# A change to a kernel

A Trainium2 kernel in Tile for eight cores. Each change is traced through the code before it is run; then its result is given, and at the end why.

## The inputs

From the reference program:

~~~python
kernel_name = 'mk_prb_d1_jaxref_r8_8176f8'
~~~

The reference program's inputs, by name, type and shape, before any split over the cores:

~~~text
L0_attn_h: bfloat16 [4, 512, 128]
L0_attn_Wq: bfloat16 [128, 1024]
L0_attn_Wk: bfloat16 [128, 1024]
L0_attn_Wv: bfloat16 [128, 1024]
L0_attn_Wo: bfloat16 [1024, 128]
L0_attn_gamma: bfloat16 [128]
L0_attn_beta: bfloat16 [128]
L0_ffn_router_w: bfloat16 [8, 128]
L0_ffn_gate_w: bfloat16 [8, 128, 256]
L0_ffn_gate_b: bfloat16 [8, 256]
L0_ffn_up_w: bfloat16 [8, 128, 256]
L0_ffn_up_b: bfloat16 [8, 256]
L0_ffn_down_w: bfloat16 [8, 256, 128]
L0_ffn_down_b: bfloat16 [8, 128]
~~~

## The kernel

This version passes the check below.

~~~python
import math
from concourse import bass, mybir
from concourse.libnrt import (
    PhysicalAddress,
    get_dma_mask_from_physical,
    logical_to_physical_core_id,
)
FP32 = mybir.dt.float32
BF16 = mybir.dt.bfloat16
U32 = mybir.dt.uint32
ACT = mybir.ActivationFunctionType
OP = mybir.AluOpType
AX = mybir.AxisListType
CORES = 8
P = 128
D = 128
NH = 8
DH = 64
TOK = 512
NE = 8
LN_EPS = 1e-5
WARM = 8
SUM_MAX = 2.0**60
SUM_MIN = 2.0**-60
L = D - 1
EVAC = (3, 5, 6, 7)
MANUAL = {mybir.EngineType.PE, mybir.EngineType.DVE, mybir.EngineType.Activation}
SCALE = 1.0 / math.sqrt(DH)
def input_shard_spec():
    return {
        "L0_attn_h": (("core_a", "core_b"), None, None),
    }
def _peer(arm, rank):
    logical = arm.logical - arm.logical % CORES + rank
    phys = logical_to_physical_core_id(logical, arm.node_id_4, trn_type="TRN2")
    return PhysicalAddress.from_phys(phys), get_dma_mask_from_physical(arm.pa.phys, phys)
def kernel(tc, ins, outs):
    from contextlib import ExitStack
    nc = tc.nc
    h = ins["L0_attn_h"]
    out = outs[0]
    groups = [list(range(CORES))]
    with ExitStack() as ctx:
        cp = ctx.enter_context(tc.sbuf_pool(name="const", bufs=1))
        fp = ctx.enter_context(tc.sbuf_pool(name="fall", bufs=2))
        wp = ctx.enter_context(tc.sbuf_pool(name="work", bufs=NE))
        dp = ctx.enter_context(tc.tile_pool(name="dram", bufs=1, space=bass.MemoryType.DRAM))
        sm = ctx.enter_context(tc.psum_pool(name="sm", bufs=2))
        scores_pool = ExitStack()
        big = scores_pool.enter_context(tc.psum_pool(name="big", bufs=3))
        x = cp.tile([P, 4, D], BF16, name="x")
        nc.sync.dma_start(
            out=x[:].rearrange("p (f n) d -> p f (n d)", n=2),
            in_=h[0, :, :].rearrange("(f p n) d -> p f (n d)", f=2, n=2),
        )
        wk = cp.tile([P, 512], BF16, name="wk")
        wq = cp.tile([P, 512], BF16, name="wq")
        wv = cp.tile([P, 512], BF16, name="wv")
        wo = cp.tile([P, 4, D], BF16, name="wo")
        hs = nc.sync.partition_id() % 2
        nc.sync.dma_start(out=wk[:], in_=ins["L0_attn_Wk"][:, bass.ds(hs * 512, 512)])
        nc.sync.dma_start(out=wq[:], in_=ins["L0_attn_Wq"][:, bass.ds(hs * 512, 512)])
        nc.sync.dma_start(out=wv[:], in_=ins["L0_attn_Wv"][:, bass.ds(hs * 512, 512)])
        rw = cp.tile([NE, D], BF16, name="rw")
        nc.sync.dma_start(out=rw[:], in_=ins["L0_ffn_router_w"][:, :])
        gw = cp.tile([P, NE, 256], BF16, name="gw")
        uw = cp.tile([P, NE, 256], BF16, name="uw")
        dw = cp.tile([P, NE, 2, D], BF16, name="dw")
        db = cp.tile([P, D], BF16, name="db")
        gam = cp.tile([P, D], BF16, name="gam")
        nc.sync.dma_start(out=wo[:], in_=ins["L0_attn_Wo"][bass.ds(hs * 512, 512), :].rearrange("(c p) d -> p c d", p=P))
        last = cp.tile([P, 2, NE, 256], BF16, name="last")
        for k, (w, n) in enumerate(((gw, "gate"), (uw, "up"))):
            nc.sync.dma_start(out=w[0:L, :, :], in_=ins[f"L0_ffn_{n}_w"][:, 0:L, :].rearrange("e d f -> d e f"))
            nc.sync.dma_start(out=w[L:D, :, :], in_=ins[f"L0_ffn_{n}_b"][:, :].unsqueeze(0))
        for k, n in enumerate(("gate", "up")):
            row = ins[f"L0_ffn_{n}_w"][:, L : L + 1, :].rearrange("e o f -> o e f")
            nc.sync.dma_start(out=last[0:L, k, :, :], in_=row.to_broadcast([L, NE, 256]))
        nc.sync.dma_start(out=dw[:], in_=ins["L0_ffn_down_w"].rearrange("e (p c) d -> p e c d", c=2))
        nc.sync.dma_start(out=gam[:], in_=ins["L0_attn_gamma"][:].partition_broadcast(P))
        nc.scalar.preload_act_table_set("natural_log_exp_and_others")
        with tc.manual_schedule(engines={mybir.EngineType.DVE}):
            ident = cp.tile([P, P], BF16, name="ident")
            nc.vector.memset(ident[:], 0.0)
            ones = cp.tile([P, TOK], BF16, name="ones")
            nc.vector.memset(ones[:], 1.0)
            eps = cp.tile([P, 1], FP32, name="eps")
            nc.vector.memset(eps[:], LN_EPS)
            mhalf = cp.tile([P, 2], FP32, name="mhalf")
            nc.vector.memset(mhalf[:], -0.5)
            hv = nc.vector.partition_id() % 2
        identf = cp.tile([P, P], FP32, name="identf")
        nc.gpsimd.affine_select(
            out=ident[:], in_=ident[:], compare_op=OP.not_equal, fill=1.0, base=0,
            pattern=[[-1, P]], channel_multiplier=1,
        )
        nc.gpsimd.memset(db[:], 0.0)
        nc.sync.dma_start(out=db[32:33, :], in_=ins["L0_attn_beta"][:].unsqueeze(0))
        xb = cp.tile([P, 256], BF16, name="xb")
        nc.sync.dma_start(out=xb[L:D, :], in_=ones[0:1, 0:256])
        nc.sync.dma_start(out=db[0:NE, :], in_=ins["L0_ffn_down_b"][:, :])
        hp = nc.gpsimd.partition_id() % 2
        vaug = cp.tile([P, 4, NH, DH + 1], BF16, name="vaug")
        iota = cp.tile([P, 2, NE], FP32, name="iota")
        recv = cp.tile([P, CORES, 2 * D], BF16, name="recv")
        prcv = cp.tile([P, 2 * D + 2], BF16, name="prcv")
        warm = big.tile([P, 2, TOK], FP32, name="big")
        for _ in range(WARM):
            nc.tensor.matmul(warm[:, 0, :], lhsT=ones[:, 0:P], rhs=ones[:], start=True, stop=True)
        xf = x[:].rearrange("p t d -> p (t d)")
        def tile_of(t):
            first = hv * 256 if t < 2 else 256 - hv * 256
            return xf[:, bass.ds(first + (t % 2) * D, D)]
        st = cp.tile([P, 4, 6], FP32, name="st")
        mv = cp.tile([P, 4, 3], FP32, name="mv")
        xn = cp.tile([P, 4, D], BF16, name="xn")
        xnT = cp.tile([P, TOK], BF16, name="xnT")
        rwT = cp.tile([P, NE], BF16, name="rwT")
        xT = cp.tile([P, 256], BF16, name="xT")
        xo = cp.tile([P, 2, D], BF16, name="xo")
        raw = cp.tile([P, 3, NE], FP32, name="raw")
        hident = cp.tile([P, P], BF16, name="hident")
        qT = cp.tile([P, 4, TOK], BF16, name="qT")
        kT = cp.tile([P, 4, TOK], BF16, name="kT")
        nc.gpsimd.tensor_copy(xo[:], x[:, bass.ds(hp * 2, 2), :])
        with tc.manual_schedule(engines=MANUAL):
            for hf in range(2):
                ts = slice(2 * hf, 2 * hf + 2)
                for t in (2 * hf, 2 * hf + 1):
                    nc.vector.bn_stats(st[:, t, :], tile_of(t))
                for t in (2 * hf, 2 * hf + 1):
                    nc.vector.bn_aggr(mv[:, t, 0:2], st[:, t, :])
                nc.scalar.activation(mv[:, ts, 2], mv[:, ts, 1], ACT.Ln, bias=eps[:, 0:1])
                nc.scalar.activation(mv[:, ts, 2], mv[:, ts, 2], ACT.Exp, scale=-0.5)
            for t in range(4):
                nc.vector.tensor_scalar(
                    xn[:, t, :], tile_of(t), mv[:, t, 0:1], mv[:, t, 2:3], OP.subtract, OP.mult
                )
            for hf in range(2):
                pt = sm.tile([P, 256], BF16, name="sm")
                for k, t in enumerate((2 * hf, 2 * hf + 1)):
                    nc.tensor.transpose(pt[:, k * P : (k + 1) * P], xn[:, t, :], ident[:])
                if hf == 0:
                    nc.scalar.copy(xnT[:, hf * 256 : (hf + 1) * 256], pt[:])
                else:
                    nc.vector.tensor_copy(xnT[:, hf * 256 : (hf + 1) * 256], pt[:])
            for i, (w, dst, hf) in enumerate(((wk, kT, 0), (wq, qT, 0), (wq, qT, 1), (wk, kT, 1))):
                cols = slice(hf * 256, hf * 256 + 256)
                quarter = big.tile([P, 2, TOK], FP32, name="big")[:, 0, 0:256] if i == 0 else sm.tile([P, 256], FP32, name="sm")[:]
                nc.tensor.matmul(quarter, lhsT=w[:, 0:P], rhs=xnT[:, cols], start=True, stop=True)
                if i == 0:
                    nc.scalar.copy(dst[:, 0, cols], quarter)
                else:
                    nc.vector.tensor_copy(dst[:, 0, cols], quarter)
                if i == 1:
                    prt = warm[:, 1, :].bitcast(BF16)[:, 0 : 256 + NE]
                    nc.tensor.transpose(prt[:, 256 : 256 + NE], rw[:], ident[0:NE, 0:NE])
                    for t in range(2):
                        nc.tensor.transpose(prt[:, t * P : (t + 1) * P], xo[:, t, :], ident[:])
                    nc.vector.tensor_copy(rwT[:], prt[:, 256 : 256 + NE])
                    nc.vector.tensor_copy(xT[:], prt[:, 0:256])
        mvo = mv[:, 0:2, :]
        xnTo = xnT[:, 0:256]
        nc.gpsimd.tensor_copy(identf[:], ident[:])
        nc.gpsimd.memset(vaug[:, :, :, DH : DH + 1], 1.0)
        for e in range(NE):
            nc.gpsimd.memset(iota[:, :, e], float(e))
        nc.gpsimd.tensor_scalar(hident[:], ident[:], 0.5, None, OP.mult)
        nc.gpsimd.memset(recv[:].bitcast(FP32), 0.0)
        lg = cp.tile([P, 2, NE], FP32, name="lg")
        top = cp.tile([P, 2, 8], FP32, name="top")
        idx = cp.tile([P, 2, 8], U32, name="idx")
        idxf = cp.tile([P, 2, 2], FP32, name="idxf")
        ex = cp.tile([P, 2, NE], FP32, name="ex")
        zs = cp.tile([P, 2], FP32, name="zs")
        m0 = cp.tile([P, 2, NE], FP32, name="m0")
        m1 = cp.tile([P, 2, NE], FP32, name="m1")
        pe = cp.tile([P, 2, NE], FP32, name="pe")
        ss = cp.tile([P, 2], FP32, name="ss")
        peT = cp.tile([P, 256], BF16, name="peT")
        nc.gpsimd.memset(peT[:], 0.0)
        nc.gpsimd.memset(peT[32:33, :], 1.0)
        pdr = dp.tile([NE, 256], BF16, name="pdr")
        pbc = cp.tile([P, NE, 256], BF16, name="pbc")
        xnp = cp.tile([P, NE, 256], BF16, name="xnp")
        def bc(ap):
            return ap.unsqueeze(2).to_broadcast([P, 2, NE])
        def router_logits():
            pl = warm[:, 0, 0 : 3 * NE].rearrange("p (n e) -> p n e", n=3)
            nc.tensor.matmul(pl[:, 2, :], lhsT=ones[:, 0:P], rhs=rwT[:], start=True, stop=True)
            for t in range(2):
                nc.tensor.matmul(
                    pl[:, t, :], lhsT=xT[:, t * P : (t + 1) * P], rhs=rwT[:], start=True, stop=True
                )
            nc.vector.tensor_copy(raw[:], pl)
        def router_top():
            nc.gpsimd.tensor_tensor(m0[:], raw[:, 2:3, :].to_broadcast([P, 2, NE]), bc(mvo[:, :, 0]), OP.mult)
            nc.gpsimd.tensor_tensor(lg[:], raw[:, 0:2, :], m0[:], OP.subtract)
            for t in range(2):
                nc.vector.max(top[:, t, :], lg[:, t, :])
            for t in range(2):
                nc.vector.max_index(idx[:, t, :], top[:, t, :], lg[:, t, :])
        def router_mask():
            nc.vector.tensor_copy(idxf[:], idx[:, :, 0:2])
            nc.vector.tensor_tensor(m0[:], iota[:], idxf[:, :, 0:1].to_broadcast([P, 2, NE]), OP.is_equal)
            nc.vector.tensor_tensor(m1[:], iota[:], idxf[:, :, 1:2].to_broadcast([P, 2, NE]), OP.is_equal)
            nc.gpsimd.tensor_tensor(lg[:], lg[:], bc(top[:, :, 0]), OP.subtract)
            nc.gpsimd.tensor_tensor(lg[:], lg[:], bc(mvo[:, :, 2]), OP.mult)
            nc.gpsimd.tensor_tensor(m0[:], m0[:], m1[:], OP.add)
        def router_exp():
            nc.scalar.activation(ex[:], lg[:], ACT.Exp)
        def router_probs():
            nc.gpsimd.tensor_tensor(pe[:], ex[:], m0[:], OP.mult)
            nc.vector.reduce_sum(zs[:], ex[:], axis=AX.X)
            nc.vector.reduce_sum(ss[:], pe[:], axis=AX.X)
        def router_scale():
            nc.vector.scalar_tensor_tensor(ss[:], zs[:], 1e-9, ss[:], OP.mult, OP.add)
            nc.vector.reciprocal(ss[:], ss[:])
            nc.gpsimd.tensor_tensor(pe[:], pe[:], bc(ss[:]), OP.mult)
        def router_spread():
            ppt = sm.tile([NE, 256], FP32, name="sm")
            for t in range(2):
                nc.tensor.transpose(ppt[:, t * P : (t + 1) * P], pe[:, t, :], identf[:])
            nc.vector.tensor_copy(peT[0:NE, :], ppt[:])
            nc.sync.dma_start(out=pdr[:], in_=peT[0:NE, :])
            for q in range(2):
                es = slice(q * 4, q * 4 + 4)
                nc.sync.dma_start(
                    out=pbc[:, es, :].rearrange("p e t -> p (e t)"),
                    in_=pdr[es, :].rearrange("e t -> (e t)").partition_broadcast(P),
                )
            nc.gpsimd.tensor_copy(xb[0:L, :], xnT[0:L, 0:256])
            for e in range(NE):
                nc.gpsimd.tensor_tensor(uw[0:L, e, :], uw[0:L, e, :], last[0:L, 1, e, :], OP.subtract)
            for e in range(NE):
                nc.gpsimd.tensor_tensor(xnp[:, e, :], xb[:], pbc[:, e, :], OP.mult)
        at = cp.tile([P, 4, NH * DH], BF16, name="at")
        atT = cp.tile([P, 4, TOK], BF16, name="atT")
        rinv = cp.tile([P, NH, 4], FP32, name="rinv")
        pts = [cp.tile([P, 4, 2, TOK], BF16, name=f"pt{c}") for c in range(4)]
        def scores_half(hf):
            ps = big.tile([P, 2, 2, 256], FP32, name="big")
            cols = slice(hf * 256, hf * 256 + 256)
            for jc in range(2):
                for k in range(2):
                    r = slice(k * DH, (k + 1) * DH)
                    nc.tensor.matmul(
                        ps[:, k, jc, :], lhsT=kT[r, 0, jc * P : (jc + 1) * P], rhs=qT[r, 0, cols],
                        start=True, stop=True,
                    )
            nc.scalar.activation(
                pts[0][:, 0:2, :, cols].rearrange("p j k i -> p k j i"), ps[:], ACT.Exp, scale=SCALE
            )
        def project(w, dst, c):
            pq = sm.tile([P, TOK], FP32, name="sm")
            nc.tensor.matmul(pq[:], lhsT=w[:, c * P : (c + 1) * P], rhs=xnT[:], start=True, stop=True)
            nc.vector.tensor_copy(dst[:, c, :], pq[:])
        def vproj(t):
            pv = sm.tile([P, TOK], FP32, name="sm")
            nc.tensor.matmul(pv[:], lhsT=xnT[:, t * P : (t + 1) * P], rhs=wv[:], start=True, stop=True)
            nc.vector.tensor_copy(vaug[:, t, :, 0:DH], pv[:].rearrange("p (n d) -> p n d", n=NH))
        def scores(c, jc):
            ps = big.tile([P, 2, TOK], FP32, name="big")
            for k in range(2):
                r = slice(k * DH, (k + 1) * DH)
                nc.tensor.matmul(
                    ps[:, k, :], lhsT=kT[r, c, jc * P : (jc + 1) * P], rhs=qT[r, c, :],
                    start=True, stop=True,
                )
            nc.scalar.activation(pts[c][:, jc, :, :], ps[:], ACT.Exp, scale=SCALE)
        pos = {}
        def pvmul(n, jcs=range(4)):
            c, k = divmod(n, 2)
            if 0 in jcs:
                pos[n] = sm.tile([P, 4, DH + 1], FP32, name="sm")
            po = pos[n]
            for jc in jcs:
                for it in range(4):
                    nc.tensor.matmul(
                        po[:, it, :], lhsT=pts[c][:, jc, k, it * P : (it + 1) * P], rhs=vaug[:, jc, n, :],
                        start=jc == 0 and it == 0, stop=jc == 3 and it == 3,
                    )
            if 3 in jcs:
                nc.vector.reciprocal(rinv[:, n, :], po[:, :, DH])
                nc.vector.tensor_mul(
                    at[:, :, n * DH : (n + 1) * DH], po[:, :, 0:DH],
                    rinv[:, n, :].unsqueeze(2).to_broadcast([P, 4, DH]),
                )
        def turn(c, pa=None):
            if pa is None:
                pa = sm.tile([P, TOK], BF16, name="sm")[:] if c == 0 else bank.tile([P, TOK], BF16, name="bank")[:]
            for it in range(4):
                nc.tensor.transpose(pa[:, it * P : (it + 1) * P], at[:, it, c * P : (c + 1) * P], ident[:])
            nc.vector.tensor_copy(atT[:, c, :], pa)
        hT = cp.tile([P, NE, 2, 256], BF16, name="hT")
        sgs, pus = {}, {}
        def gate_weights(q):
            es = slice(2 * q, 2 * q + 2)
            nc.vector.tensor_tensor(gw[0:L, es, :], gw[0:L, es, :], last[0:L, 0, es, :], OP.subtract)
        def gate(e):
            pg = bank.tile([P, 2, 256], FP32, name="bank")
            for c in range(2):
                nc.tensor.matmul(pg[:, c, :], lhsT=gw[:, e, c::2], rhs=xb[:], start=True, stop=True)
            sg = wp.tile([P, 2, 256], BF16, name="sg")
            nc.scalar.activation(sg[:], pg[:], ACT.Silu)
            sgs[e] = sg
        def first_gates():
            pg = big.tile([P, 2, TOK], FP32, name="big")
            for e in range(2):
                for c in range(2):
                    nc.tensor.matmul(
                        pg[:, e, c * 256 : (c + 1) * 256], lhsT=gw[:, e, c::2], rhs=xb[:], start=True, stop=True
                    )
            sg = wp.tile([P, 2, 2, 256], BF16, name="sg2")
            nc.scalar.activation(sg[:].rearrange("p e c t -> p e (c t)"), pg[:], ACT.Silu)
            for e in range(2):
                sgs[e] = sg[:, e, :, :]
        def up(e):
            pu = bank.tile([P, 2, 256], FP32, name="bank")
            for c in range(2):
                nc.tensor.matmul(pu[:, c, :], lhsT=uw[:, e, c::2], rhs=xnp[:, e, :], start=True, stop=True)
            pus[e] = pu
        def evac(e):
            su = wp.tile([P, 2, 256], BF16, name="su")
            nc.scalar.copy(su[:], pus[e][:])
            pus[e] = su
        def hidden(e, toks=slice(0, 256)):
            nc.vector.tensor_mul(hT[:, e, :, toks], pus[e][:, :, toks], sgs[e][:, :, toks])
        def down(e, ts=range(2)):
            for t in ts:
                for c in range(2):
                    nc.tensor.matmul(
                        pd[t], lhsT=hT[:, e, c, t * P : (t + 1) * P], rhs=dw[:, e, c, :],
                        start=False, stop=(e == NE - 1 and c == 1),
                    )
        good = cp.tile([P, 2], BF16, name="good")
        ext = cp.tile([P, 2], FP32, name="ext")
        flag = cp.tile([1, 1], U32, name="flag")
        def check_sums():
            sums = rinv[:].rearrange("p n t -> p (n t)")
            nc.vector.tensor_reduce(ext[:, 0:1], sums, axis=AX.X, op=OP.max)
            nc.vector.tensor_reduce(ext[:, 1:2], sums, axis=AX.X, op=OP.min)
            nc.vector.tensor_scalar(ext[:, 0:1], ext[:, 0:1], 1.0 / SUM_MIN, None, OP.is_le)
            nc.vector.scalar_tensor_tensor(
                good[:], ext[:, 1:2].to_broadcast([P, 2]), 1.0 / SUM_MAX, ext[:, 0:1].to_broadcast([P, 2]),
                OP.is_ge, OP.mult,
            )
        def count_sums():
            pc = bank.tile([P, 2], FP32, name="bank")
            nc.tensor.matmul(pc[:], lhsT=ones[:, 0:P], rhs=good[:], start=True, stop=True)
            nc.vector.tensor_copy(psend[:, 2 * D : 2 * D + 2], pc[:])
        psend = cp.tile([P, 2 * D + 2], BF16, name="psend")
        y = cp.tile([P, 2, D], FP32, name="y")
        with tc.manual_schedule(engines=MANUAL | {mybir.EngineType.Pool}):
            scores_half(0)
            router_logits()
            project(wk, kT, 1)
            scores_half(1)
            project(wq, qT, 1)
            scores(0, 2)
            vproj(0)
            router_top()
            scores(0, 3)
            vproj(1)
            router_mask()
            scores(1, 0)
            router_exp()
            project(wk, kT, 2)
            scores(1, 1)
            project(wq, qT, 2)
            scores(1, 2)
            vproj(2)
            vproj(3)
            router_probs()
            scores(1, 3)
            scores(2, 0)
            router_scale()
            pvmul(0)
            project(wk, kT, 3)
            scores(2, 1)
            router_spread()
            scores(2, 2)
            project(wq, qT, 3)
            pvmul(1)
            gate_weights(0)
            scores(2, 3)
            scores(3, 0)
            pvmul(2)
            gate_weights(1)
            pvmul(3)
            gate_weights(2)
            scores(3, 1)
            scores(3, 2)
            turn(0)
            gate_weights(3)
            scores(3, 3)
            nc.scalar.preload_act_table_set("silu_and_others")
            pvmul(4)
            first_gates()
            pvmul(5)
            scores_pool.close()
            bank = ctx.enter_context(tc.psum_pool(name="bank", bufs=6, reuse_waits="tile"))
            turn(1)
            pvmul(6, range(3))
            pvmul(7, range(3))
            pvmul(6, range(3, 4))
            pvmul(7, range(3, 4))
            turn(2)
            up(0)
            gate(2)
            check_sums()
            gate(3)
            turn(3)
            pw = sm.tile([P, 4, D], FP32, name="sm")
            for it in range(4):
                nc.tensor.matmul(
                    pw[:, it, :], lhsT=xnT[:, it * P : (it + 1) * P], rhs=hident[:], start=it == 0, stop=False
                )
            for c in range(4):
                if c == 2:
                    gate(4)
                if c == 3:
                    hidden(0)
                    count_sums()
                for it in range(4):
                    nc.tensor.matmul(
                        pw[:, it, :], lhsT=atT[:, c, it * P : (it + 1) * P], rhs=wo[:, c, :],
                        start=False, stop=(c == 3 and it == 3),
                    )
            nc.scalar.copy(psend[:, 0 : 2 * D], pw[:, 2:4, :].rearrange("p n d -> p (n d)"))
            up(1)
            gate(5)
            hidden(1)
        res = cp.tile([P, 2, D], BF16, name="res")
        st2 = cp.tile([P, 2, 6], FP32, name="st2")
        mv2 = cp.tile([P, 2, 2], FP32, name="mv2")
        rs2 = cp.tile([P, 2], FP32, name="rs2")
        w1 = cp.tile([P, 2, D], FP32, name="w1")
        def norm_stats():
            nc.vector.tensor_add(
                y[:], pw[:, 0:2, :], prcv[:, 0 : 2 * D].rearrange("p (n d) -> p n d", n=2)
            )
            nc.vector.tensor_tensor(flag[:], psend[0:1, 2 * D : 2 * D + 1], prcv[0:1, 2 * D : 2 * D + 1], OP.add)
            row_stats()
        def row_stats():
            for t in range(2):
                nc.vector.bn_stats(st2[:, t, :], y[:, t, :])
            for t in range(2):
                nc.vector.bn_aggr(mv2[:, t, :], st2[:, t, :])
            nc.gpsimd.tensor_scalar(rs2[:], mv2[:, :, 1], LN_EPS, None, OP.add)
            nc.gpsimd.tensor_tensor(rs2[:], rs2[:], mhalf[:], OP.pow)
        def norm_apply():
            for t in range(2):
                nc.vector.scalar_tensor_tensor(w1[:, t, :], y[:, t, :], mv2[:, t, 0:1], gam[:], OP.subtract, OP.mult)
        def attention_with_max():
            nc.gpsimd.tensor_copy(y[:], xn[:, 0:2, :])
            with tc.For_i(0, 8 * P, P, hint_engines=()) as c:
                cs = bass.ds(c, P)
                fw = fp.tile([P, 4, P], BF16, name="fw")
                for i, w in enumerate(("L0_attn_Wk", "L0_attn_Wq", "L0_attn_Wv")):
                    nc.sync.dma_start(out=fw[:, i, :], in_=ins[w][:, cs])
                nc.sync.dma_start(out=fw[:, 3, :], in_=ins["L0_attn_Wo"][cs, :])
                fk = fp.tile([P, TOK], BF16, name="fk")
                fq = fp.tile([P, 256], BF16, name="fq")
                fv = fp.tile([P, 4, P], BF16, name="fv")
                fa = fp.tile([P, 2, P], BF16, name="fa")
                pb = bank.tile([P, TOK], FP32, name="bank")
                pk, pq, ps, po = pb[:], pb[:, 0:256], pb[:], pb[:, 0:P]
                pv = pb[:].rearrange("p (t d) -> p t d", t=4)
                pt = pb[:].bitcast(BF16)[:, 0:TOK].rearrange("p (t d) -> p t d", t=4)
                nc.tensor.matmul(pk, lhsT=fw[:, 0, :], rhs=xnT[:], start=True, stop=True)
                nc.vector.tensor_copy(fk[:], pk)
                nc.tensor.matmul(pq, lhsT=fw[:, 1, :], rhs=xnTo, start=True, stop=True)
                nc.vector.tensor_copy(fq[:], pq)
                for t in range(4):
                    nc.tensor.matmul(
                        pv[:, t, :], lhsT=xnT[:, t * P : (t + 1) * P], rhs=fw[:, 2, :], start=True, stop=True
                    )
                nc.vector.tensor_copy(fv[:], pv)
                for k in range(2):
                    r = slice(k * DH, (k + 1) * DH)
                    for t in range(2):
                        nc.tensor.matmul(
                            ps, lhsT=fq[r, t * P : (t + 1) * P], rhs=fk[r, :], start=True, stop=True
                        )
                        fm = fp.tile([P, 3], FP32, name="fm")
                        nc.vector.tensor_reduce(fm[:, 0:1], ps, axis=AX.X, op=OP.max)
                        nc.vector.tensor_scalar(fm[:, 1:2], fm[:, 0:1], -SCALE, None, OP.mult)
                        fe = fp.tile([P, TOK], BF16, name="fe")
                        nc.scalar.activation(
                            fe[:], ps, ACT.Exp, bias=fm[:, 1:2], scale=SCALE, accum_out=fm[:, 2:3]
                        )
                        nc.vector.reciprocal(fm[:, 2:3], fm[:, 2:3])
                        for j in range(4):
                            nc.tensor.transpose(pt[:, j, :], fe[:, j * P : (j + 1) * P], ident[:])
                        ft = fp.tile([P, 4, P], BF16, name="ft")
                        nc.vector.tensor_copy(ft[:], pt)
                        for j in range(4):
                            nc.tensor.matmul(po[:, 0:DH], lhsT=ft[:, j, :], rhs=fv[:, j, r], start=j == 0, stop=j == 3)
                        nc.vector.tensor_scalar(fa[:, t, r], po[:, 0:DH], fm[:, 2:3], None, OP.mult)
                for t in range(2):
                    nc.tensor.transpose(pt[:, 0, :], fa[:, t, :], ident[:])
                    ft = fp.tile([P, P], BF16, name="ft")
                    nc.vector.tensor_copy(ft[:], pt[:, 0, :])
                    nc.tensor.matmul(po, lhsT=ft[:], rhs=fw[:, 3, :], start=True, stop=True)
                    nc.vector.tensor_add(y[:, t, :], y[:, t, :], po)
            row_stats()
            norm_apply()
        with tc.collective(replica_groups=groups, shared_outs=[prcv[:], recv[:]], sems=3) as cc:
            s_pair, s_near, s_far = cc.sems
            for arm in tc.SwitchCoreId([mybir.EngineType.Pool], n=512):
                rank = arm.logical % CORES
                pa_, mask = _peer(arm, rank ^ 1)
                cc.remote_dma(
                    prcv[:], psend[:], remote_sem=s_pair, pid=pa_.pnc, routing_id=pa_.rid, dma_engine_mask=mask
                )
            cc.wait_inc(s_pair, 16, acquire=[prcv[:]])
            pd = [sm.tile([P, D], FP32, name="sm")[:], bank.tile([P, D], FP32, name="bank")[:]]
            with tc.manual_schedule(engines=MANUAL):
                for t in range(2):
                    nc.tensor.matmul(pd[t], lhsT=ident[:], rhs=xo[:, t, :], start=True, stop=False)
                    nc.tensor.matmul(pd[t], lhsT=peT[:, t * P : (t + 1) * P], rhs=db[:], start=False, stop=False)
                up(2)
                gate(6)
                up(3)
                evac(3)
                gate(7)
                down(0)
                hidden(2)
                down(1)
                norm_stats()
                up(4)
                up(5)
                evac(5)
                hidden(3)
                down(2)
                up(6)
                evac(6)
                hidden(4)
                norm_apply()
                up(7)
                evac(7)
                down(3)
                down(4)
                hidden(5)
                hidden(6)
                down(5)
                safe = nc.values_load(flag[0:1, 0:1], min_val=0, max_val=2 * P)
                down(6)
                for t in range(2):
                    hidden(7, slice(t * P, t * P + P))
                    down(7, (t,))
                with tc.If(safe < 2 * P, preferred_fallthrough_block=False):
                    attention_with_max()
                for t in range(2):
                    nc.vector.scalar_tensor_tensor(res[:, t, :], w1[:, t, :], rs2[:, t : t + 1], pd[t], OP.mult, OP.add)
            for arm in tc.SwitchCoreId([mybir.EngineType.Pool], n=512):
                rank = arm.logical % CORES
                if rank == 0:
                    cc.wait_inc(s_near, 16 * 3, acquire=[recv[:, 1:4, :]])
                    cc.wait_inc(s_far, 8 * 4, acquire=[recv[:, 4:8, :]])
                else:
                    pa_, mask = _peer(arm, 0)
                    cc.remote_dma(
                        recv[:, rank, :], res[:].rearrange("p n d -> p (n d)"), remote_sem=s_near if rank < 4 else s_far,
                        pid=pa_.pnc, routing_id=pa_.rid, dma_engine_mask=mask,
                    )
        rows = out[:, :, :].flatten_outer_dims().rearrange("(r p n) d -> p r (n d)", p=P, n=2)
        nc.scalar.dma_start(out=rows[:, 0, :], in_=res[:].rearrange("p n d -> p (n d)"))
        nc.sync.dma_start(out=rows[:, 1:4, :], in_=recv[:, 1:4, :])
        nc.scalar.dma_start(out=rows[:, 4:8, :], in_=recv[:, 4:8, :])
~~~

## The check

Each version is built for the chip and then run in the instruction-level simulator with its race detector on. The run must end, and the outputs must be finite and agree with the reference within bounds. A version can fail by a data race, a semaphore race, a deadlock, NaN or inf, wrong values, a read of memory that it has not written, or a refusal by the build. The simulator fills memory that was never written with NaN and refuses most reads of bytes that still belong to an earlier tile. Tile gives a tile its slot at its first write; tiles of one tag take their slots in the order in which the code first writes them, while other ready work may be reordered; a deadlock over slots is found when the kernel is built.

## Change 1, to the kernel above

~~~diff
--- before.py
+++ after.py
@@ -146,7 +146,7 @@
                     nc.vector.tensor_copy(xnT[:, hf * 256 : (hf + 1) * 256], pt[:])
             for i, (w, dst, hf) in enumerate(((wk, kT, 0), (wq, qT, 0), (wq, qT, 1), (wk, kT, 1))):
                 cols = slice(hf * 256, hf * 256 + 256)
-                quarter = big.tile([P, 2, TOK], FP32, name="big")[:, 0, 0:256] if i == 0 else sm.tile([P, 256], FP32, name="sm")[:]
+                quarter = big.tile([P, 2, TOK], FP32, name="big")[:, 0, 0:256] if i in (0, 1) else sm.tile([P, 256], FP32, name="sm")[:]
                 nc.tensor.matmul(quarter, lhsT=w[:, 0:P], rhs=xnT[:, cols], start=True, stop=True)
                 if i == 0:
                     nc.scalar.copy(dst[:, 0, cols], quarter)
@@ -400,6 +400,8 @@
             pvmul(5)
             scores_pool.close()
             bank = ctx.enter_context(tc.psum_pool(name="bank", bufs=6, reuse_waits="tile"))
+            for _ in range(0):
+                nc.tensor.matmul(bank.tile([P, 2], FP32, name="bank")[0:1, :], lhsT=ones[:, 0:1], rhs=good[:], start=True, stop=True)
             turn(1)
             pvmul(6, range(3))
             pvmul(7, range(3))
~~~

### Trace

1. Hunk one: the `quarter` selection uses `big` for `i in (0, 1)` instead of `i == 0`. It touches tags "big" (3 slots) and "sm" (2 slots), with view `[:, 0, 0:256]` of a `[P, 2, TOK]` FP32 tile. Hunk two: a `for _ in range(0)` around a matmul into a "bank" tile reading `good`.

2. Hunk two runs zero trips. `bank.tile(...)` is never called, no instruction is traced, and `good` is not read before `check_sums` writes it. It closes.

3. Space: a "big" tile is 2 * 512 * 4 = 4096 bytes per partition, or two banks, and three slots take six. The "sm" tag has two one-bank slots, making eight in all. The slot size and `bufs` are unchanged, so the total stays eight.

4. Operand legality for i = 1: the output is 256 fp32 columns, 1024 bytes, at the start of a two-bank slot, within one bank. `lhsT=wq[:, 0:P]` is [128, 128] and `rhs=xnT[:, 0:256]`. The output is [128, 256] with `start=True`. The evacuation is `nc.vector.tensor_copy(dst[:, 0, cols], quarter)`, with one PSUM input and a bf16 SBUF output of the same shape. Only columns 0:256 are written and only they are read, so no unwritten word is touched.

5. First writes of "big" tiles, in order: `warm` (warmup matmuls), Q0 (i = 0), Q1 (i = 1), then `ps` of `scores_half(0)`, `ps` of `scores_half(1)`, `scores(0, 2)`. Before the change Q1 was absent. With slots A, B, C: warm A, Q0 B, Q1 C.

6. Is `warm` dead when Q1 arrives, and could Q1 take its banks? It is not dead: at i = 1 `prt = warm[:, 1, :].bitcast(BF16)` receives three transposes, and `router_logits` later writes `warm[:, 0, 0:24]` and copies it to `raw`. Q1 takes C, a different pair of banks. The DVE read of Q1 therefore does not meet the PE transposes into A in a bank.

7. Does `scores_half(0)` now find a slot? All three have been given out, and `warm` is released only after `router_logits`, which stands behind `scores_half(0)` in the manual PE order. If it had to take A, PE would block ahead of the matmuls that free A: a cycle. Q0 in B, however, has one reader, `nc.scalar.copy(dst[:, 0, cols], quarter)`. That stands before the Exp on ACT and needs only the PE matmul of Q0. B can be freed without anything from `scores_half(0)`.

8. The outcome turns on whether slots rotate strictly or come from those released. Tile allocates from a free pool. The passing code tests this too. "bank" tiles in order are turn1, turn2, up0, gate2, gate3, turn3, gate4, pc, up1, gate5, pd[1], up2, gate6, up3, gate7, up4, up5. Modulo 6, `pd[1]` is index 10, slot 4, and `up(5)` is index 16, also slot 4. `pd[1]` lives until `res`, after `down(7)`, which needs `up(5)` through `hidden(5)`. Strict rotation would lock there, so released slots are taken out of turn. `scores_half(0)` takes B or C.

9. Next trips: `scores_half(1)` needs another slot. Q1 in C is freed by the DVE copy inside the i = 1 trip, and `warm` in A by the `raw` copy in `router_logits`. Both stand ahead on DVE and wait only on earlier PE work. `scores(0, 2)` takes the remaining one. From there the tag returns to its old rhythm, each `ps` freed by one Exp; the last user, `first_gates`, is freed by its Silu before its two banks pass to "bank".

10. The "sm" side: formerly pt0, pt1, Q1, Q2, Q3; now pt0, pt1, Q2, Q3, then `project` tiles. Q2 reuses a slot whose `pt` was read by ACT or DVE into `xnT`. Both copies stand before Q2 in program order, and Q2 itself reads `xnT[:, 256:512]`. Q3 takes a slot freed by a `pt` copy. Neither wait points backward.

11. Could reuse of B race? PE writes `ps` over Q0 after ACT's read, a cross-engine reuse. Tile generates the semaphores for slot release, and the tile differs in view but not in slot. The same holds for C, whose earlier reader is DVE. `qT[:, 0, 0:256]` keeps its writer and is read by `scores_half(0)` under its tracked dependency. Values are identical.

12. Weighing: hunk two is empty. The riskiest new access is the `scores_half(0)` write with `warm` still held; the line closing it is the ACT copy of Q0, which frees a slot ahead of it. No race, shape fault or space fault follows, so a pass is the forecast, with a slot deadlock as the residual risk.

Verdict before the run: it passes the check (chance of passing: 90 in 100).

### Result

The version passed the check.

## Why change 1 passed

A near version read memory that it had not written, or went out of bounds:

~~~text
concourse.bass_interp.WorkerFailure: Worker process crashed during simulation: 1 (exit code 1), 2 (exit code 1), 3 (exit code 1), 4 (exit code 1), 5 (exit code 1), 6 (exit code 1), 7 (exit code 1), 8 (exit code 1)
Worker 1 raised RuntimeError: Attempt to read data for sbuf tensor good_269 (id: 60) accessed memory that's uninitialized
(The other workers' errors are in this exception's `raised`, and on stderr.)
~~~

From that version to this one:

~~~diff
--- before.py
+++ after.py
@@ -147,5 +147,5 @@
             for i, (w, dst, hf) in enumerate(((wk, kT, 0), (wq, qT, 0), (wq, qT, 1), (wk, kT, 1))):
                 cols = slice(hf * 256, hf * 256 + 256)
-                quarter = big.tile([P, 2, TOK], FP32, name="big")[:, 0, 0:256] if i == 0 else sm.tile([P, 256], FP32, name="sm")[:]
+                quarter = big.tile([P, 2, TOK], FP32, name="big")[:, 0, 0:256] if i in (0, 1) else sm.tile([P, 256], FP32, name="sm")[:]
                 nc.tensor.matmul(quarter, lhsT=w[:, 0:P], rhs=xnT[:, cols], start=True, stop=True)
                 if i == 0:
@@ -401,5 +401,5 @@
             scores_pool.close()
             bank = ctx.enter_context(tc.psum_pool(name="bank", bufs=6, reuse_waits="tile"))
-            for _ in range(2):
+            for _ in range(0):
                 nc.tensor.matmul(bank.tile([P, 2], FP32, name="bank")[0:1, :], lhsT=ones[:, 0:1], rhs=good[:], start=True, stop=True)
             turn(1)
~~~

The tighter place is the "big" tag, with `bufs=3`. `warm`, the i = 0 quarter and the new i = 1 quarter come before `scores_half(0)`, while `warm` is still needed by `router_logits`, issued later on PE.

No cycle forms. The i = 0 tile is released by `nc.scalar.copy(dst[:, 0, cols], quarter)` and the i = 1 tile by `nc.vector.tensor_copy(dst[:, 0, cols], quarter)`. Both copies precede `scores_half(0)` and produce `kT` and `qT` columns 0:256, which its matmuls need anyway. The slot wait therefore points at work already required. The tile keeps the tag's shape, and only its written columns 0:256 are read.

The second hunk is harmless because `range(0)` traces nothing. The near version had `range(2)` there: two matmuls with `rhs=good[:]` placed before `check_sums()`, the only writer of `good`. Its message names that tile, `good_269`, as uninitialized. The rule comes from that message and the stated check: a matmul's `rhs` in SBUF read before any write is refused. The near version also kept the i = 1 quarter in "sm", but `good` has no part in that line.

On a chip. No chip run of this version is shown, and a pass in the simulator leaves that open.

The trace in hindsight. The forecast was right. Step 7 decided the slot question and step 2 the loop. Recounted: 4096 bytes and two banks per "big" slot, six plus two banks in all, three transposes into `prt`, 24 columns in `router_logits`, and "bank" indices 10 and 16, both 4 modulo 6. Step 7 could have added that `scores_half(0)` already depends on both quarter copies through `kT` and `qT`. The pass settles the residual doubt about a slot deadlock. Which physical slot each tile received, assumed in step 5, is not shown by the run.

To carry over. When a short-lived PSUM tile moves to a tag that a long-lived tile also holds, check that the next claimant's slot can be freed by copies issued before it. When a loop around a new read has a literal trip count, run that count first, then look for the writer of the operand ahead of it.
